# A change to a kernel

A Trainium2 kernel in raw Bass. Each change is traced through the code before it is run; then its result is given, and at the end why.

## The inputs

The reference program's inputs, by name, type and shape:

~~~text
x: float32 [8, 128, 128]
ctx_1024: float32 [8, 120, 128]
mask_BxSxS2_bf0: bool [8, 128, 120]
L0_attn_ln_g: float32 [128]
L0_attn_ln_b: float32 [128]
L0_attn_w_qkvb: float32 [128, 512]
L0_attn_b_qkvb: float32 [512]
L0_attn_w_out: float32 [128, 128]
L0_attn_b_out: float32 [128]
L0_xattn_Wq: float32 [128, 1024]
L0_xattn_Wk: float32 [128, 1024]
L0_xattn_Wv: float32 [128, 1024]
L0_xattn_Wr: float32 [128, 1024]
L0_xattn_ub_w: float32 [64]
L0_xattn_vb_w: float32 [64]
L0_xattn_head_w: float32 [128, 16]
L0_xattn_Wo: float32 [1024, 128]
L0_xattn_ln_g: float32 [128]
L0_xattn_ln_b: float32 [128]
L0_ffn_Wg: float32 [128, 8]
L0_ffn_W1: float32 [8, 128, 176]
L0_ffn_W2: float32 [8, 128, 176]
L0_ffn_W3: float32 [8, 176, 128]
L0_ffn_Ws1: float32 [128, 352]
L0_ffn_Ws2: float32 [128, 352]
L0_ffn_Ws3: float32 [352, 128]
~~~

## The kernel

This version passes the check below. Parts that the changes do not touch are left out, as marked.

~~~python
import concourse.bass as bass
from concourse import mybir
from contextlib import ExitStack
B, T, C = 8, 128, 128
NH, DH = 16, 8
CH = 32
NC = T // CH
J = 120
XH, DK = 16, 64
PAIRS = XH // 2
# ... lines 11 to 17 stand in the diff
HCH = EXP + EXP // 2 + 3
BANK = 512
# ... lines 20 to 30 stand in the diff
    ctx = ExitStack()
    with ctx:
        def sb(name, shape, dt=fp32):
            return ctx.enter_context(nc.sbuf_tensor(name, shape, dt))
        def sem(name):
            return ctx.enter_context(nc.semaphore(name))
        hk = sb("hk", [128, PAIRS, B, J])
        hv = sb("hv", [J, B, XH * DK])
        xs = sb("xs", [128, B, C])
        qn = sb("qn", [128, B, C])
        qT = sb("qT", [128, B * T])
# ... lines 42 to 56 stand in the diff
        mv = sb("mv", [128, B, 2])
        rs = sb("rs", [128, B])
        var = sb("var", [128, B])
# ... lines 60 to 67 stand in the diff
        region = sb("region", [128, REGION])
        at = [0]
        def cut(*shape, p=128):
            n = 1
            for s in shape:
                n *= s
            assert at[0] + n <= REGION, at[0] + n
            a = region[0:p, at[0]:at[0] + n]
            at[0] += n
            names = "abcd"[:len(shape)]
            if len(shape) == 1:
                return a
            return a.rearrange(f"p ({' '.join(names)}) -> p {' '.join(names)}",
                               **dict(zip(names, shape)))
# ... lines 82 to 96 left out
        ctxT_s = cut(B, J)
        sq = z.rearrange("p b t -> p (b t)")
        attT = sq
# ... lines 100 to 113 stand in the diff
        hid = cut(HCH, GT)
        gact = cut(4, GT)
        y3 = cut(B, C)
# ... lines 117 to 119 left out
        ps = ctx.enter_context(nc.psum_tensor("ps", [128, 8, BANK], fp32))
        ld = {n: sem("ld_" + n) for n in
# ... lines 122 to 155 left out
        mask_ready = sem("mask_ready")
        relb_ps = sem("relb_ps")
        relb_ready = sem("relb_ready")
        x2_ps = sem("x2_ps")
        qn_ready = sem("qn_ready")
        qnT_ps = sem("qnT_ps")
        qT_ready = sem("qT_ready")
# ... lines 163 to 171 stand in the diff
        pT_ps = sem("pT_ps")
        pT_ready = sem("pT_ready")
# ... lines 174 to 181 stand in the diff
        z3_ready = sem("z3_ready")
        z3T_ps = sem("z3T_ps")
        z3T_ready = sem("z3T_ready")
        route_ps = sem("route_ps")
        logits_ready = sem("logits_ready")
        route_sub = sem("route_sub")
        route_exp = sem("route_exp")
        up_ps = sem("up_ps")
        act_ready = sem("act_ready")
        hid_ready = sem("hid_ready")
        down_ps = sem("down_ps")
        down_used = sem("down_used")
        stored = sem("stored")
        vec = sem("vec")
        pool_own = sem("pool_own")
# ... lines 197 to 217 stand in the diff
            for h in range(2):
                sp.dma_start(xs[:, h * GB:(h + 1) * GB, :],
                             x[h * GB:(h + 1) * GB, :, :].rearrange("b t c -> t b c")).then_inc(ld[f"x{h}"], 16)
            sp.dma_start(ident[:, :], consts[:, 0:128]).then_inc(ld["ident"], 16)
            sp.dma_start(wqkvb_s, w_qkvb).then_inc(ld["wqkvb"], 16)
            sp.dma_start(same_head[:, :], consts[:, 128:256]).then_inc(ld["same"], 16)
            sp.dma_start(sel.rearrange("p a b -> p (a b)"), consts[:, 256:256 + DH * 128]).then_inc(ld["sel"], 16)
            sp.dma_start(rows_s[:, :, :].rearrange("p a c -> p (a c)"),
                         rows.rearrange("a c -> (a c)").partition_broadcast(128)).then_inc(ld["rows"], 16)
            sp.dma_start(WrT_s[:, :, :], WrT).then_inc(ld["Wr"], 16)
            sp.dma_start(ctxT_s, ctxT).then_inc(ld["ctx"], 16)
# ... lines 229 to 241 stand in the diff
            for b in range(B):
                sp.wait_ge(down_used, 3 * (b + 1))
                sp.dma_start(out[b, :, :], y3[:, b, :]).then_inc(stored, 16)
            sp.wait_ge(stored, 16 * B)
        @block.gpsimd
        def _(pool):
            nc.gpsimd.memset(neg_half[:, :], -0.5).then_inc(pool_own, 1)
            pool.wait_ge(pool_own, 1)
            def inverse_roots(i, g):
                pool.wait_ge(var_ready, i + 1)
                nc.gpsimd.tensor_tensor(rs[:, g * GB:(g + 1) * GB], var[:, g * GB:(g + 1) * GB],
                                        neg_half[:, 0:GB], ALU.pow).then_inc(rs_ready, 1)
# ... lines 254 to 263 left out
            nc.gpsimd.tensor_tensor(kkv[:, :, 0:T - 1], kv[:, :, 0:T - 1], kv[:, :, 1:T],
                                    ALU.mult).then_inc(kk_ready, 1)
            pool.wait_ge(ld["rows"], 16)
            nc.gpsimd.tensor_tensor(xs[:, :, :], xs[:, :, :],
                                    rows_s[:, 0:1, :].to_broadcast([128, B, C]), ALU.add).then_inc(base_ready, 1)
            pool.wait_ge(ld["mask"], 16)
# ... lines 270 to 278 stand in the diff
            act.wait_ge(ld["cols"], 16)
            for h in range(2):
                act.wait_ge(zT_ps, h + 1)
                nc.scalar.activation(nT[:, h * GT:(h + 1) * GT], ps[:, h, :], ACT.Identity,
                                     scale=cols_s[:, 0:1], bias=cols_s[:, 1:2]).then_inc(nT_ready, 1)
            for h in range(2):
                act.wait_ge(k_ps, h + 1)
                nc.scalar.activation(sq[:, h * GT:(h + 1) * GT], ps[:, 2 + h, :], ACT.Square,
                                     bias=cols_s[:, 3:4]).then_inc(sq_ready, 1)
                nc.scalar.activation(kT[:, h * GT:(h + 1) * GT], ps[:, 2 + h, :], ACT.Identity,
                                     bias=cols_s[:, 3:4]).then_inc(kT_ready, 1)
# ... lines 290 to 332 left out
            for h in range(2):
                act.wait_ge(beta_ps, h + 1)
                nc.scalar.activation(beta[:, h * GT:(h + 1) * GT], ps[:, 6 + h, :], ACT.Tanh,
                                     bias=small[:, 0:1], scale=0.5).then_inc(beta_ready, 1)
            spread_out(kx, 0, 1)
            for h in range(2):
                act.wait_ge(v_ps, h + 1)
                nc.scalar.activation(vT[:, h * GT:(h + 1) * GT], ps[:, h, :], ACT.Identity,
                                     bias=cols_s[:, 4:5]).then_inc(v_ready, 1)
# ... lines 342 to 345 left out
            for h in range(2):
                act.wait_ge(q_ps, h + 1)
                nc.scalar.activation(qT[:, h * GT:(h + 1) * GT], ps[:, 6 + h, :], ACT.Identity,
                                     bias=cols_s[:, 2:3]).then_inc(q_ready, 1)
# ... lines 350 to 352 left out
            for r in range(2):
                nc.scalar.activation(relb[:, r:XH:2], ps[:, 6 + r, r:XH:2], ACT.Copy).then_inc(relb_ready, 1)
# ... lines 355 to 361 left out
            att_out(1)
            chunk_out(3)
            att_out(2)
# ... lines 365 to 441 stand in the diff
            norms = [0]
            def own(ins):
                ins.then_inc(vec, 1)
                count[0] += 1
            def settle():
                dve.wait_ge(vec, count[0])
# ... lines 448 to 526 left out
            for t in range(T):
# ... lines 528 to 543 left out
                if s == CH - 1:
                    dve.wait_ge(scan_step, done + (3 if t < T - 1 else 2))
                    dve.wait_ge(spread_ev, 4 * c + 4)
                    nc.vector.tensor_tensor(qx[:, c % 2, :, :, :], hist[:, :, :, 0:DH], qx[:, c % 2, :, :, :],
                                            ALU.mult).then_inc(scan_done, 1)
            dve.wait_ge(base_ready, 1)
            for g in range(NG):
                b0, b1 = g * GB, (g + 1) * GB
                dve.wait_ge(x2_ps, g + 1)
                own(nc.vector.tensor_tensor(xs[:, b0:b1, :], xs[:, b0:b1, :],
                                            ps[:, g, :].rearrange("p (b c) -> p b c", b=GB), ALU.add))
                settle()
                stats(xs, b0, b1)
                aggregate(b0, b1)
# ... lines 558 to 580 stand in the diff
                elif stage == 2:
                    variance(b0, b1)
                elif stage == 3:
                    normalise(qn, qn, b0, b1, 7 + 2 * g)
                elif stage == 4:
                    settle()
                    own(nc.vector.tensor_tensor(qn[:, b0:b1, :], qn[:, b0:b1, :],
                                                rows_s[:, 1:2, :].to_broadcast([128, GB, C]), ALU.mult))
                elif stage == 5:
                    settle()
                    own(nc.vector.tensor_tensor(qn[:, b0:b1, :], qn[:, b0:b1, :],
                                                rows_s[:, 2:3, :].to_broadcast([128, GB, C]), ALU.add))
                elif stage == 6:
                    settle()
                    own(nc.vector.tensor_tensor(xs[:, b0:b1, :], xs[:, b0:b1, :], qn[:, b0:b1, :], ALU.add))
                elif stage == 7:
                    settle()
                    stats(xs, b0, b1)
                elif stage == 8:
                    aggregate(b0, b1)
                elif stage == 9:
                    variance(b0, b1)
                else:
                    normalise(qn, xs, b0, b1, 8 + 2 * g, z3_ready)
# ... lines 605 to 611 stand in the diff
                top1 = rt[:, 3, :, 0:1].to_broadcast([128, GB, EXP])
                top2 = rt[:, 3, :, 1:2].to_broadcast([128, GB, EXP])
                settle()
                if stage == 0:
                    dve.wait_ge(logits_ready, g + 1)
                    for b in range(GB):
                        own(nc.vector.max(rt[:, 3, b, :], rt[:, 0, b, :]))
                elif stage == 1:
                    nc.vector.tensor_tensor(rt[:, 1, :, :], logit, top1, ALU.subtract).then_inc(route_sub, 1)
# ... lines 621 to 639 left out
                elif stage == 9:
                    dve.wait_ge(route_exp, g + 1)
# ... lines 642 to 649 left out
            ROUTE = 13
            def hidden(g, i):
                u = g * HCH + i
# ... lines 653 to 659 stand in the diff
                    u = b * 3 + m
                    bank = 4 + u % 3
                    dve.wait_ge(down_ps, u + 1)
                    if m == 0:
                        nc.vector.tensor_tensor(y3[:, b, :], ps[:, bank, 0:C], xs[:, b, :],
                                                ALU.add).then_inc(down_used, 1)
# ... lines 666 to 668 left out
                    for e in range(4):
# ... lines 670 to 673 left out
                        ins = nc.vector.scalar_tensor_tensor(
                            y3[:, b, :], ps[:, bank, e * C:(e + 1) * C], pw[:, b, ex:ex + 1],
                            y3[:, b, :], ALU.mult, ALU.add)
                        if e == 3:
# ... lines 678 to 728 stand in the diff
                    if stage < POST:
                        post(1, stage)
            logits(1)
# ... lines 732 to 740 left out
        def _(pe):
# ... lines 742 to 837 left out
            for b in range(B):
                ins = nc.tensor.transpose(ps[:, b // GB, (b % GB) * C:(b % GB + 1) * C],
                                          attT[:, b * T:(b + 1) * T], ident[:, :])
                if b % GB == GB - 1:
                    ins.then_inc(x2_ps, 1)
# ... lines 843 to 927 stand in the diff
                for bl in range(GB):
                    b = g * GB + bl
                    tok = slice(bl * T, (bl + 1) * T)
                    for m in range(3):
                        u = b * 3 + m
                        bank = 4 + u % 3
# ... lines 934 to 950 left out
                        ins.then_inc(down_ps, 1)
            queries(0)
# ... lines 953 to 1023 stand in the diff
            down(0)
            for i in range(HCH):
                up(1, i)
            down(1)
def _layout(i):
    import numpy as np
    a = {k: np.asarray(v) for k, v in i.items()}
    def heads(w):
        return np.ascontiguousarray(w.reshape(C, DK, XH).transpose(0, 2, 1).reshape(C, XH * DK))
# ... lines 1033 to 1042 stand in the diff
    sel = np.stack([same * (p[:, None] % DH == j) for j in range(DH)], 1).astype(np.float32)
    consts = np.concatenate([ident, same, sel.reshape(128, DH * 128)], 1)
    def up(w, ws):
        o = np.zeros((C, HCH, 128), np.float32)
        o[:, :EXP] = w[:, :, :128].transpose(1, 0, 2)
        for e in range(EXP):
            r = 64 * (e % 2)
            o[:, EXP + e // 2, r:r + REST] = w[e, :, 128:]
        o[:, 12] = ws[:, 0:128]
        o[:, 13] = ws[:, 128:256]
        o[:, 14, :SHID - 256] = ws[:, 256:]
        return o
# ... lines 1055 to 1064 left out
    cols = np.stack([a["L0_attn_ln_g"], a["L0_attn_ln_b"], bq[0], bq[1], bq[2], bq[3],
                     twice(a["L0_xattn_ub_w"]), twice(a["L0_xattn_vb_w"])], 1)
    rows = np.stack([a["L0_attn_b_out"], a["L0_xattn_ln_g"], a["L0_xattn_ln_b"]])
# ... lines 1068 to 1079 stand in the diff
def kernel(**inputs):
    import numpy as np
    import concourse.bacc as bacc
# ... lines 1083 to 1095 left out
~~~

## The check

Each version is built for the chip and then run in the instruction-level simulator with its race detector on. The run must end, and the outputs must be finite and agree with the reference within bounds. A version can fail by a data race, a semaphore race, a deadlock, NaN or inf, wrong values, a read of memory that it has not written, or a refusal by the build. The simulator fills memory that was never written with NaN and refuses most reads of bytes that still belong to an earlier tile.

## Change 1, to the kernel above

~~~diff
--- before.py
+++ after.py
@@ -11,7 +11,6 @@
 GB = 4
 NG = B // GB
 GT = GB * T
-NREL = T + J - 1
 EXP, HID = 8, 176
 REST = HID - 128
 SHID = 352
@@ -20,11 +19,12 @@
 LN_EPS = 1e-5
 NORM_EPS = 1e-6
 SCALE = float(C) ** -0.5
-NEG = -1.0e9
-def layer(nc, x, ctxT, maskT, w_qkvb, w_out, cols, rows, consts, Wq, Wk, Wv, WrT, Wo, head_w, rel_tab,
+NEG = -2.0 ** 60
+def layer(nc, x, ctxT, mask, w_qkvb, w_out, cols, rows, consts, Wq, Wk, Wv, WrT, Wo, head_w, rot_tab,
           Wg, W1, W2, W3, out):
     fp32 = mybir.dt.float32
     u8 = mybir.dt.uint8
+    bf16 = mybir.dt.bfloat16
     ALU = mybir.AluOpType
     ACT = mybir.ActivationFunctionType
     AX = mybir.AxisListType.X
@@ -42,15 +42,16 @@
         Wq_s = sb("Wq_s", [128, XH * DK])
         WrT_s = sb("WrT_s", [128, PAIRS, C])
         Wo_s = sb("Wo_s", [128, PAIRS, C])
-        rel_s = sb("rel_s", [128, NREL])
+        turn_s = sb("turn_s", [128, 2 * T + J])
         ident = sb("ident", [128, 128])
         same_head = sb("same_head", [128, 128])
         hw_s = sb("hw_s", [128, XH])
         Wg_s = sb("Wg_s", [128, EXP])
         rows_s = sb("rows_s", [128, 3, C])
         cols_s = sb("cols_s", [128, 8])
-        maskadd = sb("maskadd", [J, B, T])
-        mask_s = sb("mask_s", [J, B, T], u8)
+        maskadd = sb("maskadd", [128, B, J], bf16)
+        mask_s = sb("mask_s", [128, B, J], u8)
+        ident_b = sb("ident_b", [128, 128], bf16)
         small = sb("small", [128, 16])
         relb = sb("relb", [128, XH])
         st = sb("st", [128, B, 6])
@@ -60,8 +61,8 @@
         neg_half = sb("neg_half", [128, B])
         nmax = sb("nmax", [128, XH * B])
         rsum = sb("rsum", [128, XH * B])
-        gate = sb("gate", [128, GB, XH])
-        rden = sb("rden", [128, XH])
+        gate = sb("gate", [128, B, XH])
+        rden = sb("rden", [128, 2, GB])
         rt = sb("rt", [128, 12, GB, EXP])
         pw = sb("pw", [128, B, EXP])
         REGION = 26624
@@ -100,14 +101,12 @@
         kk = xn.rearrange("p b t -> p (b t)")
         gT = kk
         at[0] = 0
-        wrel = cut(T, GB * XH)
-        relT = cut(GB * XH, T, p=J)
-        hqu = cut(PAIRS, GT)
-        pbuf = cut(4, 4, J)
-        pT = cut(4, 4, T, p=J)
-        osc = cut(XH * DK)
-        oT = cut(PAIRS, T)
-        at[0] = 0
+        hqu = cut(4, GT)
+        wsw = cut(2, GT)
+        wrot = cut(4, GT)
+        pbuf = cut(4, GB, J)
+        pT = cut(4, GB, T, p=J)
+        oT = cut(2, GB, T)
         W1_s = cut(HCH, 128)
         W2_s = cut(HCH, 128)
         W3_s = cut(HCH, C)
@@ -163,9 +162,10 @@
         hq_ps = sem("hq_ps")
         hq_ev = sem("hq_ev")
         w_ps = sem("w_ps")
-        w_ev = sem("w_ev")
-        rel_ps = sem("rel_ps")
-        rel_ev = sem("rel_ev")
+        w_swapped = sem("w_swapped")
+        w_sines = sem("w_sines")
+        w_cosines = sem("w_cosines")
+        w_ready = sem("w_ready")
         s_ps = sem("s_ps")
         max_ready = sem("max_ready")
         p_ready = sem("p_ready")
@@ -174,8 +174,8 @@
         o_ps = sem("o_ps")
         gate_ps = sem("gate_ps")
         gate_t = sem("gate_t")
-        osc_ready = sem("osc_ready")
-        oT_ps = sem("oT_ps")
+        identb_ready = sem("identb_ready")
+        p_scaled = sem("p_scaled")
         oT_ready = sem("oT_ready")
         y_ps = sem("y_ps")
         y_ready = sem("y_ready")
@@ -197,21 +197,22 @@
         CTX_UNITS = [("k", g, p) for g in range(NG) for p in range(PAIRS)] + \
                     [("v", b, h) for b in range(B) for h in range(2)]
         CTX_SPLIT = 16
-        NU = GB * 4
-        TURN, VALUES = 2, 3
-        STEPS = NU + 7
-        SCALE_AT, OT_AT, Y_AT, SUM_AT = (5, 7), (7, 8), 9, 10
-        def due(i, at):
-            return (i - at) // 4 if i >= at and (i - at) % 4 == 0 and (i - at) // 4 < GB else None
-        def hq_bank(g, p):
-            return 4 + p % 4 if g == 0 else p % 3
-        def head(q4, h):
-            return 8 * (q4 // 2) + 2 * h + q4 % 2
+        NU = NG * XH
+        NP = NU // 2
+        SCORES, SCALED, TURN, VALUES, LAST = 3, 4, 5, 6, 7
+        STEPS = NU + LAST
+        HALF = XH - 1 + LAST
+        POST_AT = {HALF + 1: (0, 1), HALF + 2: (2,), HALF + 3: (3, 4), HALF + 4: (5, 6), HALF + 5: (7, 8),
+                   HALF + 6: (9,), HALF + 7: (10,)}
+        Z3_AT = HALF + 8
+        ROUTE_AT = Z3_AT + 1
+        UP_FROM = max(NU, Z3_AT + 1)
+        UP_EARLY = STEPS - UP_FROM
+        S_BANK, W_BANK, HQ_BANK, PT_BANK, O_BANK, Y_BANK, MISC = 0, 2, 3, 4, 5, 6, 7
+        def up_bank(u):
+            return 2 if u < 3 or u % 2 == 0 else 0
         def expert(m, e):
             return 2 * e + m - 1
-        HQ_EARLY = 4
-        UP_FROM = NU + 2
-        UP_EARLY = STEPS - UP_FROM
         block = ctx.enter_context(nc.Block())
         @block.sync
         def _(sp):
@@ -229,13 +230,13 @@
             sp.dma_start(Wk_s, Wk).then_inc(ld["Wk"], 16)
             sp.dma_start(Wv_s, Wv).then_inc(ld["Wv"], 16)
             sp.dma_start(wout_s, w_out).then_inc(ld["wout"], 16)
-            sp.dma_start(mask_s[:, :, :], maskT).then_inc(ld["mask"], 16)
+            sp.dma_start(mask_s[:, :, :], mask).then_inc(ld["mask"], 16)
             sp.dma_start(Wq_s[:, :], Wq).then_inc(ld["Wq"], 16)
-            sp.dma_start(rel_s[:, :], rel_tab).then_inc(ld["tail"], 16)
+            sp.dma_start(turn_s[:, :], rot_tab).then_inc(ld["tail"], 16)
             sp.dma_start(hw_s[:, :], head_w).then_inc(ld["tail"], 16)
             sp.dma_start(Wg_s[:, :], Wg).then_inc(ld["tail"], 16)
             sp.dma_start(Wo_s[:, :, :], Wo).then_inc(ld["Wo"], 16)
-            sp.wait_ge(rel_ps, NG * T // 8)
+            sp.wait_ge(x2_ps, NG)
             sp.dma_start(W1_s, W1).then_inc(ld["moe"], 16)
             sp.dma_start(W2_s, W2).then_inc(ld["moe"], 16)
             sp.dma_start(W3_s, W3).then_inc(ld["moe"], 16)
@@ -270,9 +271,16 @@
             nc.gpsimd.tensor_scalar(maskadd[:, :, :], mask_s[:, :, :], NEG, None, ALU.mult).then_inc(mask_ready, 1)
             for i in range(4, 6):
                 inverse_roots(i, i % 2)
-            for g in range(NG):
-                inverse_roots(6 + 2 * g, g)
-                inverse_roots(7 + 2 * g, g)
+            for k in range(NU):
+                pool.wait_ge(w_sines, k + 1)
+                pool.wait_ge(w_cosines, k + 1)
+                nc.gpsimd.tensor_tensor(wrot[:, k % 4, :], wrot[:, k % 4, :], wsw[:, k % 2, :],
+                                        ALU.add).then_inc(w_ready, 1)
+                for stage in POST_AT.get(k, ()):
+                    if stage in (2, 9):
+                        inverse_roots(6 + stage // 9, 0)
+            for i in range(8, 10):
+                inverse_roots(i, 1)
         @block.scalar
         def _(act):
             act.dma_start(cols_s[:, :], cols).then_inc(ld["cols"], 16)
@@ -365,77 +373,80 @@
             att_out(3)
             def queries_out(g):
                 act.wait_ge(qnT_ps, g + 1)
-                nc.scalar.activation(qT[:, g * GT:(g + 1) * GT], ps[:, 2 + g, :], ACT.Copy).then_inc(qT_ready, 1)
-            def hq_out(g, p):
-                act.wait_ge(hq_ps, g * PAIRS + p + 1)
-                nc.scalar.activation(hqu[:, p, :], ps[:, hq_bank(g, p), :], ACT.Identity,
+                nc.scalar.activation(qT[:, g * GT:(g + 1) * GT], ps[:, MISC if g else W_BANK, :],
+                                     ACT.Copy).then_inc(qT_ready, 1)
+            def hq_out(pair):
+                act.wait_ge(hq_ps, pair + 1)
+                if pair >= 4:
+                    act.wait_ge(s_ps, 2 * (pair - 4) + 2)
+                nc.scalar.activation(hqu[:, pair % 4, :], ps[:, HQ_BANK, :], ACT.Identity,
                                      scale=SCALE, bias=small[:, 1:2]).then_inc(hq_ev, 1)
+            def swap(k):
+                n = k % XH
+                act.wait_ge(w_ps, k + 1)
+                if k >= 2:
+                    act.wait_ge(w_ready, k - 1)
+                for r in (0, 64):
+                    ins = nc.scalar.activation(wsw[r:r + 64, k % 2, :], ps[64 - r:128 - r, W_BANK, :],
+                                               ACT.Identity, bias=relb[64 - r:128 - r, n:n + 1])
+                ins.then_inc(w_swapped, 1)
+            def exponentials(k):
+                act.wait_ge(max_ready, k + 1)
+                if k >= 4:
+                    act.wait_ge(pT_ps, k - 3)
+                for b in range(GB):
+                    c = GB * k + b
+                    ins = nc.scalar.activation(pbuf[:, k % 4, b, :], ps[:, S_BANK + k % 2, b * J:(b + 1) * J],
+                                               ACT.Exp, bias=nmax[:, c:c + 1], accum_out=rsum[:, c:c + 1])
+                ins.then_inc(p_ready, 1)
+            def outputs_out(pair):
+                act.wait_ge(o_ps, 2 * pair + 2)
+                if pair >= 2:
+                    act.wait_ge(y_ps, pair - 1)
+                nc.scalar.activation(oT[:, pair % 2, :, :], ps[:, O_BANK, :].rearrange("p (b i) -> p b i", b=GB),
+                                     ACT.Copy).then_inc(oT_ready, 1)
             def z3_out(g):
                 act.wait_ge(z3T_ps, g + 1)
-                nc.scalar.activation(qT[:, g * GT:(g + 1) * GT], ps[:, 4, :], ACT.Copy).then_inc(z3T_ready, 1)
+                nc.scalar.activation(qT[:, g * GT:(g + 1) * GT], ps[:, MISC, :], ACT.Copy).then_inc(z3T_ready, 1)
             def gate_act(g, i):
                 u = g * HCH + i
                 act.wait_ge(up_ps, u + 1)
                 if u >= 4:
                     act.wait_ge(hid_ready, u - 3)
-                nc.scalar.activation(gact[:, u % 4, :], ps[:, (u % 2) * 2, :], ACT.Silu).then_inc(act_ready, 1)
+                nc.scalar.activation(gact[:, u % 4, :], ps[:, up_bank(u), :], ACT.Silu).then_inc(act_ready, 1)
+            def route_exponentials(g):
+                act.wait_ge(route_sub, g + 1)
+                nc.scalar.activation(rt[:, 2, :, :], rt[:, 1, :, :], ACT.Exp).then_inc(route_exp, 1)
+            nc.scalar.activation(ident_b[:, :], ident[:, :], ACT.Copy).then_inc(identb_ready, 1)
             queries_out(0)
-            for p in range(PAIRS):
-                hq_out(0, p)
+            hq_out(0)
             queries_out(1)
-            for g in range(NG):
-                if g:
-                    for p in range(2 * HQ_EARLY, PAIRS):
-                        hq_out(g, p)
-                act.wait_ge(relb_ready, 2)
-                for n in range(XH):
-                    act.wait_ge(w_ps, g * XH + n + 1)
-                    nc.scalar.activation(
-                        wrel.rearrange("p i (b n) -> p b i n", n=XH)[:, :, :, n],
-                        ps[:, n % 4, :].rearrange("p (b i) -> p b i", b=GB),
-                        ACT.Identity, bias=relb[:, n:n + 1]).then_inc(w_ev, 1)
-                if g:
+            for s in range(STEPS):
+                if SCORES <= s < NU + SCORES:
+                    exponentials(s - SCORES)
+                if s < NU:
+                    swap(s)
+                if s == 1:
+                    act.wait_ge(gate_ps, 1)
+                    nc.scalar.activation(gate[:, :, :], ps[:, MISC, 0:B * XH].rearrange("p (b n) -> p b n", b=B),
+                                         ACT.Tanh, scale=0.5).then_inc(gate_t, 1)
+                if s % 2 == 1 and (s + 1) // 2 < NP:
+                    hq_out((s + 1) // 2)
+                if s >= VALUES and (s - VALUES) % 2 == 1 and s - VALUES < NU:
+                    outputs_out((s - VALUES) // 2)
+                if s == Z3_AT:
                     z3_out(0)
-                act.wait_ge(gate_ps, g + 1)
-                nc.scalar.activation(gate[:, :, :],
-                                     ps[:, 7, 128:128 + GB * XH].rearrange("p (b n) -> p b n", b=GB),
-                                     ACT.Tanh, scale=0.5).then_inc(gate_t, 1)
-                for i in range(STEPS):
-                    k = g * NU + i
-                    if i < NU:
-                        b, q4 = k // 4, k % 4
-                        act.wait_ge(max_ready, k + 1)
-                        if k >= 4:
-                            act.wait_ge(pT_ps, k - 3)
-                        for h in range(4):
-                            n = b * XH + head(q4, h)
-                            ins = nc.scalar.activation(pbuf[:, k % 4, h, :], ps[:, i % 3, h * J:(h + 1) * J],
-                                                       ACT.Exp, bias=nmax[:, 4 * k + h:4 * k + h + 1],
-                                                       accum_out=rsum[:, n:n + 1])
-                        ins.then_inc(p_ready, 1)
-                    if g == 1 and i == 9:
-                        act.wait_ge(route_sub, 1)
-                        nc.scalar.activation(rt[:, 2, :, :], rt[:, 1, :, :], ACT.Exp).then_inc(route_exp, 1)
-                    for h in range(2):
-                        if (bl := due(i, OT_AT[h])) is not None:
-                            b = g * GB + bl
-                            act.wait_ge(oT_ps, 2 * b + h + 1)
-                            nc.scalar.activation(oT[:, 4 * h:4 * h + 4, :],
-                                                 ps[:, 7, :].rearrange("p (a i) -> p a i", a=4),
-                                                 ACT.Copy).then_inc(oT_ready, 1)
-                    if g == 0 and NU <= i < NU + HQ_EARLY:
-                        hq_out(1, 2 * (i - NU))
-                        hq_out(1, 2 * (i - NU) + 1)
-                    if g == 1 and i >= UP_FROM:
-                        gate_act(0, i - UP_FROM)
+                if s == ROUTE_AT + 2:
+                    route_exponentials(0)
+                if s >= UP_FROM:
+                    gate_act(0, s - UP_FROM)
             for i in range(UP_EARLY, HCH):
                 gate_act(0, i)
             z3_out(1)
             for i in range(HCH):
                 gate_act(1, i)
                 if i == 3:
-                    act.wait_ge(route_sub, 2)
-                    nc.scalar.activation(rt[:, 2, :, :], rt[:, 1, :, :], ACT.Exp).then_inc(route_exp, 1)
+                    route_exponentials(1)
         @block.vector
         def _(dve):
             count = [0]
@@ -558,23 +569,48 @@
                 variance(b0, b1)
             for g in range(NG):
                 normalise(qn, xs, g * GB, (g + 1) * GB, 5 + g, qn_ready)
-            def scale_half(b, h):
-                bl, hs = b % GB, slice(8 * h, 8 * h + 8)
-                own(nc.vector.reciprocal(rden[:, hs], rsum[:, b * XH + 8 * h:b * XH + 8 * h + 8]))
+            def maximum(k):
+                dve.wait_ge(s_ps, k + 1)
+                nc.vector.tensor_reduce(nmax[:, GB * k:GB * k + GB],
+                                        ps[:, S_BANK + k % 2, 0:GB * J].rearrange("p (b j) -> p b j", b=GB),
+                                        AX, ALU.max, negate=True).then_inc(max_ready, 1)
+            def denominators(k):
+                dve.wait_ge(p_ready, k + 1)
+                own(nc.vector.reciprocal(rden[:, k % 2, :], rsum[:, GB * k:GB * k + GB]))
+            def gate_over_denominator(k):
+                g, n = k // XH, k % XH
                 settle()
-                own(nc.vector.tensor_tensor(gate[:, bl, hs], gate[:, bl, hs], rden[:, hs], ALU.mult))
+                own(nc.vector.tensor_tensor(rden[:, k % 2, :], rden[:, k % 2, :],
+                                            gate[:, g * GB:(g + 1) * GB, n], ALU.mult))
+            def scale_rows(k):
                 settle()
-                dve.wait_ge(o_ps, 4 * b + 2 * h + 2)
-                if b >= 1:
-                    dve.wait_ge(oT_ps, 2 * (b - 1) + h + 1)
-                nc.vector.tensor_tensor(
-                    osc[:, h * BANK:(h + 1) * BANK].rearrange("p (n d) -> p n d", d=DK),
-                    ps[:, 5 + h, :].rearrange("p (n d) -> p n d", d=DK),
-                    gate[:, bl, hs].unsqueeze(2).to_broadcast([128, 8, DK]), ALU.mult).then_inc(osc_ready, 1)
+                nc.vector.tensor_tensor(pbuf[:, k % 4, :, :], pbuf[:, k % 4, :, :],
+                                        rden[:, k % 2, :].unsqueeze(2).to_broadcast([128, GB, J]),
+                                        ALU.mult).then_inc(p_scaled, 1)
+            def table(i):
+                return turn_s[:, i * T:(i + 1) * T].unsqueeze(1).to_broadcast([128, GB, T])
+            def sines(k):
+                n = k % XH
+                dve.wait_ge(w_ps, k + 1)
+                if k >= 4:
+                    dve.wait_ge(s_ps, k - 3)
+                nc.vector.scalar_tensor_tensor(wrot[:, k % 4, :].rearrange("p (b i) -> p b i", b=GB),
+                                               ps[:, W_BANK, :].rearrange("p (b i) -> p b i", b=GB),
+                                               relb[:, n:n + 1], table(0), ALU.add, ALU.mult).then_inc(w_sines, 1)
+            def cosines(k):
+                dve.wait_ge(w_swapped, k + 1)
+                v = wsw[:, k % 2, :].rearrange("p (b i) -> p b i", b=GB)
+                nc.vector.tensor_tensor(v, v, table(1), ALU.mult).then_inc(w_cosines, 1)
+            def turned_out(k):
+                dve.wait_ge(pT_ps, k + 1)
+                if k >= 4:
+                    dve.wait_ge(o_ps, k - 3)
+                nc.vector.tensor_copy(pT[:, k % 4, :, :], ps[0:J, PT_BANK, :].rearrange("p (b i) -> p b i", b=GB)
+                                      ).then_inc(pT_ready, 1)
             def post(g, stage):
                 b0, b1 = g * GB, (g + 1) * GB
                 if stage == 0:
-                    dve.wait_ge(y_ready, b1)
+                    dve.wait_ge(y_ready, g + 1)
                     stats(qn, b0, b1)
                 elif stage == 1:
                     aggregate(b0, b1)
@@ -605,7 +641,7 @@
             POST = 11
             def logits(g):
                 dve.wait_ge(route_ps, g + 1)
-                nc.vector.tensor_copy(rt[:, 0, :, :], ps[:, 4, 0:GB * EXP].rearrange("p (b e) -> p b e", b=GB)
+                nc.vector.tensor_copy(rt[:, 0, :, :], ps[:, MISC, 0:GB * EXP].rearrange("p (b e) -> p b e", b=GB)
                                       ).then_inc(logits_ready, 1)
             def route(g, stage):
                 logit = rt[:, 0, :, :]
@@ -653,7 +689,7 @@
                 dve.wait_ge(act_ready, u + 1)
                 if i == 0 and g:
                     dve.wait_ge(down_ps, g * GB * 3)
-                nc.vector.tensor_tensor(hid[:, i, :], gact[:, u % 4, :], ps[:, (u % 2) * 2 + 1, :],
+                nc.vector.tensor_tensor(hid[:, i, :], gact[:, u % 4, :], ps[:, up_bank(u) + 1, :],
                                         ALU.mult).then_inc(hid_ready, 1)
             def experts_sum(b):
                 for m in range(3):
@@ -678,51 +714,48 @@
                             ins.then_inc(down_used, 1)
                         else:
                             own(ins)
-            for g in range(NG):
-                if g:
-                    for stage in range(POST):
-                        post(0, stage)
-                dve.wait_ge(mask_ready, 1)
-                for i8 in range(T // 8):
-                    u = g * (T // 8) + i8
-                    dve.wait_ge(rel_ps, u + 1)
-                    nc.vector.tensor_tensor(
-                        relT[:, :, 8 * i8:8 * i8 + 8].rearrange("p (b n) i -> p i b n", b=GB),
-                        ps[0:J, i8 % 4, :].rearrange("p (i b n) -> p i b n", i=8, b=GB),
-                        maskadd[:, g * GB:(g + 1) * GB, 8 * i8:8 * i8 + 8]
-                        .rearrange("p b i -> p i b").unsqueeze(3).to_broadcast([J, 8, GB, XH]),
-                        ALU.add).then_inc(rel_ev, 1)
-                if g:
+            def attended(g):
+                b0, b1 = g * GB, (g + 1) * GB
+                dve.wait_ge(y_ps, (g + 1) * PAIRS)
+                nc.vector.tensor_tensor(qn[:, b0:b1, :], qn[:, b0:b1, :],
+                                        ps[:, Y_BANK, :].rearrange("p (b c) -> p b c", b=GB),
+                                        ALU.add).then_inc(y_ready, 1)
+            dve.wait_ge(ld["tail"], 48)
+            dve.wait_ge(relb_ready, 2)
+            for s in range(STEPS):
+                if SCORES <= s < NU + SCORES:
+                    maximum(s - SCORES)
+                k = s - SCALED
+                scaling = 0 <= k < NU
+                if s == SCALED:
+                    dve.wait_ge(gate_t, 1)
+                    own(nc.vector.tensor_scalar(gate[:, :, :], gate[:, :, :], 0.5, 0.5, ALU.mult, ALU.add))
+                if scaling:
+                    denominators(k)
+                if s < NU:
+                    sines(s)
+                if scaling:
+                    gate_over_denominator(k)
+                if s < NU:
+                    cosines(s)
+                if scaling:
+                    scale_rows(k)
+                if TURN <= s < NU + TURN:
+                    turned_out(s - TURN)
+                if s == HALF:
+                    attended(0)
+                for stage in POST_AT.get(s, ()):
+                    post(0, stage)
+                if s == ROUTE_AT:
                     logits(0)
-                dve.wait_ge(gate_t, g + 1)
-                own(nc.vector.tensor_scalar(gate[:, :, :], gate[:, :, :], 0.5, 0.5, ALU.mult, ALU.add))
-                settle()
-                for i in range(STEPS):
-                    k = g * NU + i
-                    if i < NU:
-                        dve.wait_ge(s_ps, k + 1)
-                        nc.vector.tensor_reduce(nmax[:, 4 * k:4 * k + 4],
-                                                ps[:, i % 3, 0:4 * J].rearrange("p (h j) -> p h j", h=4),
-                                                AX, ALU.max, negate=True).then_inc(max_ready, 1)
-                    if TURN <= i < NU + TURN:
-                        kt = k - TURN
-                        dve.wait_ge(pT_ps, kt + 1)
-                        if kt >= 4:
-                            dve.wait_ge(o_ps, kt - 3)
-                        nc.vector.tensor_copy(pT[:, kt % 4, :, :],
-                                              ps[0:J, 3 + kt % 2, :].rearrange("p (h i) -> p h i", h=4)
-                                              ).then_inc(pT_ready, 1)
-                    for h in range(2):
-                        if (bl := due(i, SCALE_AT[h])) is not None:
-                            scale_half(g * GB + bl, h)
-                    if (bl := due(i, SUM_AT)) is not None:
-                        b = g * GB + bl
-                        dve.wait_ge(y_ps, b + 1)
-                        nc.vector.tensor_tensor(qn[:, b, :], qn[:, b, :], ps[:, 7, 0:C], ALU.add).then_inc(y_ready, 1)
-                    if g and 2 <= i < 2 + ROUTE:
-                        route(0, i - 2)
-                    if g and i >= UP_FROM:
-                        hidden(0, i - UP_FROM)
+                for stage in (2 * (s - ROUTE_AT - 1), 2 * (s - ROUTE_AT - 1) + 1):
+                    if 0 <= stage < ROUTE:
+                        route(0, stage)
+                if s >= UP_FROM:
+                    hidden(0, s - UP_FROM)
+            for stage in range(2 * (STEPS - ROUTE_AT - 1), ROUTE):
+                route(0, stage)
+            attended(1)
             for i in range(UP_EARLY, HCH):
                 hidden(0, i)
                 for stage in (2 * (i - UP_EARLY), 2 * (i - UP_EARLY) + 1):
@@ -843,85 +876,92 @@
             def queries(g):
                 for bl in range(GB):
                     pe.wait_ge(qn_ready, g * GB + bl + 1)
-                    ins = nc.tensor.transpose(ps[:, 2 + g, bl * T:(bl + 1) * T], qn[:, g * GB + bl, :], ident[:, :])
+                    ins = nc.tensor.transpose(ps[:, MISC if g else W_BANK, bl * T:(bl + 1) * T],
+                                              qn[:, g * GB + bl, :], ident[:, :])
                 ins.then_inc(qnT_ps, 1)
-            def hq_project(g, p):
-                back = 4 if g == 0 else 3
-                if p >= back:
-                    pe.wait_ge(hq_ev, g * PAIRS + p - back + 1)
-                nc.tensor.matmul(ps[:, hq_bank(g, p), :], Wq_s[:, p * 128:(p + 1) * 128],
+            def hq_project(pair):
+                g, p = pair // PAIRS, pair % PAIRS
+                if pair:
+                    pe.wait_ge(hq_ev, pair)
+                nc.tensor.matmul(ps[:, HQ_BANK, :], Wq_s[:, p * 128:(p + 1) * 128],
                                  qT[:, g * GT:(g + 1) * GT], start=True, stop=True).then_inc(hq_ps, 1)
-            def scores(g, i):
-                k = g * NU + i
-                b, q4 = k // 4, k % 4
-                bl = b % GB
-                if i >= 3:
-                    pe.wait_ge(p_ready, k - 2)
-                for h in range(4):
-                    n = head(q4, h)
-                    r = 64 * (n % 2)
-                    nc.tensor.matmul(ps[:, i % 3, h * J:(h + 1) * J], relT[:, bl * XH + n, :],
-                                     ident[0:J, 0:J], is_transpose=True, start=True, stop=False)
-                    ins = nc.tensor.matmul(ps[:, i % 3, h * J:(h + 1) * J],
-                                           hqu[r:r + 64, n // 2, bl * T:(bl + 1) * T],
-                                           hk[r:r + 64, n // 2, b, :], start=False, stop=True)
+            def relative(k):
+                n, r = k % XH, 64 * (k % 2)
+                pe.wait_ge(hq_ev, k // 2 + 1)
+                if k:
+                    pe.wait_ge(w_swapped, k)
+                    pe.wait_ge(w_sines, k)
+                nc.tensor.matmul(ps[:, W_BANK, :], WrT_s[r:r + 64, n // 2, :], hqu[r:r + 64, (k // 2) % 4, :],
+                                 start=True, stop=True).then_inc(w_ps, 1)
+            def scores(k):
+                g, n, r = k // XH, k % XH, 64 * (k % 2)
+                bank = S_BANK + k % 2
+                pe.wait_ge(w_ready, k + 1)
+                if k >= 2:
+                    pe.wait_ge(p_ready, k - 1)
+                nc.tensor.matmul(ps[:, bank, 0:GB * J], ident_b[:, :], maskadd[:, g * GB:(g + 1) * GB, :],
+                                 start=True, stop=False)
+                for bl in range(GB):
+                    tok = slice(bl * T, (bl + 1) * T)
+                    nc.tensor.matmul(ps[:, bank, bl * J:(bl + 1) * J], wrot[:, k % 4, tok], turn_s[:, 2 * T:],
+                                     start=False, stop=False)
+                    ins = nc.tensor.matmul(ps[:, bank, bl * J:(bl + 1) * J], hqu[r:r + 64, (k // 2) % 4, tok],
+                                           hk[r:r + 64, n // 2, g * GB + bl, :], start=False, stop=True)
                 ins.then_inc(s_ps, 1)
             def turn(k):
-                pe.wait_ge(p_ready, k + 1)
-                if k >= 2:
-                    pe.wait_ge(pT_ready, k - 1)
-                for h in range(4):
-                    ins = nc.tensor.transpose(ps[0:J, 3 + k % 2, h * T:(h + 1) * T], pbuf[:, k % 4, h, :],
+                pe.wait_ge(p_scaled, k + 1)
+                if k:
+                    pe.wait_ge(pT_ready, k)
+                for bl in range(GB):
+                    ins = nc.tensor.transpose(ps[0:J, PT_BANK, bl * T:(bl + 1) * T], pbuf[:, k % 4, bl, :],
                                               ident[:, :])
                 ins.then_inc(pT_ps, 1)
             def values(k):
-                b, q4 = k // 4, k % 4
+                g, n, r = k // XH, k % XH, 64 * (k % 2)
                 pe.wait_ge(pT_ready, k + 1)
-                if b >= 1 and q4 % 2 == 0:
-                    pe.wait_ge(osc_ready, 2 * (b - 1) + q4 // 2 + 1)
-                for h in range(4):
-                    n = head(q4, h)
-                    ins = nc.tensor.matmul(ps[:, 5 + n // 8, (n % 8) * DK:(n % 8 + 1) * DK],
-                                           pT[:, k % 4, h, :], hv[:, b, n * DK:(n + 1) * DK],
+                if k % 2 == 0 and k:
+                    pe.wait_ge(oT_ready, k // 2)
+                for bl in range(GB):
+                    ins = nc.tensor.matmul(ps[r:r + 64, O_BANK, bl * T:(bl + 1) * T],
+                                           hv[:, g * GB + bl, n * DK:(n + 1) * DK], pT[:, k % 4, bl, :],
                                            start=True, stop=True)
                 ins.then_inc(o_ps, 1)
-            def turn_outputs(b, h):
-                pe.wait_ge(osc_ready, 2 * b + h + 1)
-                if h:
-                    pe.wait_ge(oT_ready, 2 * b + h)
-                elif b:
-                    pe.wait_ge(y_ready, b)
-                if b % GB == 0:
-                    pe.wait_ge(gate_t, b // GB + 1)
-                for p in range(4):
-                    ins = nc.tensor.transpose(ps[:, 7, p * T:(p + 1) * T],
-                                              osc[:, (4 * h + p) * 128:(4 * h + p + 1) * 128], ident[:, :])
-                ins.then_inc(oT_ps, 1)
-            def last_product(b):
-                pe.wait_ge(oT_ready, 2 * b + 2)
-                for p in range(PAIRS):
-                    ins = nc.tensor.matmul(ps[:, 7, 0:C], oT[:, p, :], Wo_s[:, p, :],
-                                           start=(p == 0), stop=(p == PAIRS - 1))
+            def last_product(pair):
+                g, p = pair // PAIRS, pair % PAIRS
+                pe.wait_ge(oT_ready, pair + 1)
+                if g and p == 0:
+                    pe.wait_ge(y_ready, g)
+                for bl in range(GB):
+                    ins = nc.tensor.matmul(ps[:, Y_BANK, bl * C:(bl + 1) * C], oT[:, pair % 2, bl, :],
+                                           Wo_s[:, p, :], start=(p == 0 and bl == 0), stop=(p == PAIRS - 1))
                 ins.then_inc(y_ps, 1)
+            def gates():
+                for b in range(B):
+                    ins = nc.tensor.matmul(ps[:, MISC, b * XH:(b + 1) * XH], qT[:, b * T:(b + 1) * T], hw_s[:, :],
+                                           start=True, stop=True)
+                ins.then_inc(gate_ps, 1)
             def turn_z3(g):
                 for bl in range(GB):
                     pe.wait_ge(z3_ready, g * GB + bl + 1)
-                    ins = nc.tensor.transpose(ps[:, 4, bl * T:(bl + 1) * T], qn[:, g * GB + bl, :], ident[:, :])
+                    ins = nc.tensor.transpose(ps[:, MISC, bl * T:(bl + 1) * T], qn[:, g * GB + bl, :], ident[:, :])
                 ins.then_inc(z3T_ps, 1)
             def route(g):
                 pe.wait_ge(z3T_ready, g + 1)
                 for bl in range(GB):
                     b = g * GB + bl
-                    ins = nc.tensor.matmul(ps[:, 4, bl * EXP:(bl + 1) * EXP], qT[:, b * T:(b + 1) * T], Wg_s[:, :],
+                    ins = nc.tensor.matmul(ps[:, MISC, bl * EXP:(bl + 1) * EXP], qT[:, b * T:(b + 1) * T], Wg_s[:, :],
                                            start=True, stop=True)
                 ins.then_inc(route_ps, 1)
             def up(g, i):
                 u = g * HCH + i
-                if u >= 2:
-                    pe.wait_ge(hid_ready, u - 1)
-                nc.tensor.matmul(ps[:, (u % 2) * 2, :], W1_s[:, i, :], qT[:, g * GT:(g + 1) * GT],
+                if u:
+                    pe.wait_ge(hid_ready, u if u < 3 else u - 1)
+                if u == 3:
+                    pe.wait_ge(p_ready, NU)
+                bank = up_bank(u)
+                nc.tensor.matmul(ps[:, bank, :], W1_s[:, i, :], qT[:, g * GT:(g + 1) * GT],
                                  start=True, stop=True)
-                nc.tensor.matmul(ps[:, (u % 2) * 2 + 1, :], W2_s[:, i, :], qT[:, g * GT:(g + 1) * GT],
+                nc.tensor.matmul(ps[:, bank + 1, :], W2_s[:, i, :], qT[:, g * GT:(g + 1) * GT],
                                  start=True, stop=True).then_inc(up_ps, 1)
             def down(g):
                 pe.wait_ge(hid_ready, (g + 1) * HCH)
@@ -953,71 +993,40 @@
             pe.wait_ge(ld["Wq"], 16)
             pe.wait_ge(ld["Wo"], 16)
             pe.wait_ge(ld["tail"], 48)
+            pe.wait_ge(identb_ready, 1)
+            pe.wait_ge(mask_ready, 1)
             pe.wait_ge(qT_ready, 1)
-            for p in range(PAIRS):
-                hq_project(0, p)
+            hq_project(0)
             queries(1)
-            pe.wait_ge(qT_ready, 2)
-            for g in range(NG):
-                if g:
-                    for p in range(2 * HQ_EARLY, PAIRS):
-                        hq_project(g, p)
-                    pe.wait_ge(pT_ready, g * NU)
-                pe.wait_ge(hq_ev, (g + 1) * PAIRS)
-                for n in range(XH):
-                    r = 64 * (n % 2)
-                    if n >= 4:
-                        pe.wait_ge(w_ev, g * XH + n - 3)
-                    nc.tensor.matmul(ps[:, n % 4, :], WrT_s[r:r + 64, n // 2, :], hqu[r:r + 64, n // 2, :],
-                                     start=True, stop=True).then_inc(w_ps, 1)
-                if g:
+            for s in range(STEPS):
+                if SCORES <= s < NU + SCORES:
+                    scores(s - SCORES)
+                if s < NU:
+                    relative(s)
+                if s == 1:
+                    pe.wait_ge(qT_ready, 2)
+                    gates()
+                if TURN <= s < NU + TURN:
+                    turn(s - TURN)
+                if s % 2 == 1 and (s + 1) // 2 < NP:
+                    hq_project((s + 1) // 2)
+                if s >= LAST and (s - LAST) % 2 == 1:
+                    last_product((s - LAST) // 2)
+                if VALUES <= s < NU + VALUES:
+                    values(s - VALUES)
+                if s == Z3_AT:
                     turn_z3(0)
-                pe.wait_ge(w_ev, (g + 1) * XH)
-                for i in range(T):
-                    if i % 8 == 0 and i >= 32:
-                        pe.wait_ge(rel_ev, g * (T // 8) + i // 8 - 3)
-                    ins = nc.tensor.matmul(ps[0:J, (i // 8) % 4, (i % 8) * 64:(i % 8 + 1) * 64],
-                                           rel_s[:, T - 1 - i:T - 1 - i + J], wrel[:, i, :],
-                                           start=True, stop=True)
-                    if i % 8 == 7:
-                        ins.then_inc(rel_ps, 1)
-                if g:
+                if s == ROUTE_AT:
                     route(0)
-                    pe.wait_ge(y_ready, g * GB)
-                for bl in range(GB):
-                    b = g * GB + bl
-                    ins = nc.tensor.matmul(ps[:, 7, 128 + bl * XH:128 + (bl + 1) * XH],
-                                           qT[:, b * T:(b + 1) * T], hw_s[:, :], start=True, stop=True)
-                ins.then_inc(gate_ps, 1)
-                pe.wait_ge(rel_ev, (g + 1) * (T // 8))
-                if g:
-                    pe.wait_ge(logits_ready, 1)
-                for i in range(STEPS):
-                    k = g * NU + i
-                    if i < NU:
-                        scores(g, i)
-                    if TURN <= i < NU + TURN:
-                        turn(k - TURN)
-                    if VALUES <= i < NU + VALUES:
-                        values(k - VALUES)
-                    for h in range(2):
-                        if (bl := due(i, OT_AT[h])) is not None:
-                            turn_outputs(g * GB + bl, h)
-                    if (bl := due(i, Y_AT)) is not None:
-                        last_product(g * GB + bl)
-                    if g == 0 and NU <= i < NU + HQ_EARLY:
-                        if i == NU:
-                            pe.wait_ge(p_ready, NU)
-                        hq_project(1, 2 * (i - NU))
-                        hq_project(1, 2 * (i - NU) + 1)
-                    if g == 1 and i >= UP_FROM:
-                        if i == UP_FROM:
-                            pe.wait_ge(ld["moe"], 48)
-                            pe.wait_ge(p_ready, NG * NU)
-                            pe.wait_ge(pT_ready, NG * NU)
-                        up(0, i - UP_FROM)
+                if s == UP_FROM:
+                    pe.wait_ge(ld["moe"], 48)
+                    pe.wait_ge(w_swapped, NU)
+                    pe.wait_ge(w_sines, NU)
+                if s >= UP_FROM:
+                    up(0, s - UP_FROM)
             for i in range(UP_EARLY, HCH):
                 up(0, i)
+            pe.wait_ge(logits_ready, 1)
             turn_z3(1)
             route(1)
             pe.wait_ge(logits_ready, 2)
@@ -1033,10 +1042,11 @@
     def by_pair(w):
         return np.ascontiguousarray(w.reshape(DK, PAIRS, 2, C).transpose(2, 0, 1, 3).reshape(128, PAIRS, C))
     freq = (1.0 / 10000.0 ** (np.arange(0, C, 2, dtype=np.float32) / np.float32(C))).astype(np.float32)
-    pos = np.arange(T - 1, -J, -1).astype(np.float32)
-    ang = pos[:, None] * freq[None, :]
-    emb = np.stack([np.sin(ang) * np.float32(0.1 * C), np.cos(ang) * np.float32(0.1 * C)], -1)
-    rel = np.ascontiguousarray(emb.reshape(NREL, C).T.astype(np.float32))
+    ang = freq.astype(np.float64)[:, None] * np.arange(T)[None, :]
+    sin, cos = np.sin(ang), np.cos(ang)
+    key = 0.1 * C * np.concatenate([cos, sin])[:, :J]
+    rot = np.concatenate([np.concatenate([sin, sin]), np.concatenate([cos, -cos]), key], 1).astype(np.float32)
+    halves = np.concatenate([np.arange(0, C, 2), np.arange(1, C, 2)])
     p = np.arange(128)
     ident = (p[:, None] == p[None, :]).astype(np.float32)
     same = (p[:, None] // DH == p[None, :] // DH).astype(np.float32)
@@ -1068,12 +1078,12 @@
     return {
         "x": a["x"],
         "ctxT": np.ascontiguousarray(a["ctx_1024"].transpose(2, 0, 1)),
-        "maskT": np.ascontiguousarray(a["mask_BxSxS2_bf0"].transpose(2, 0, 1)),
+        "mask": np.ascontiguousarray(a["mask_BxSxS2_bf0"].transpose(1, 0, 2)),
         "w_qkvb": a["L0_attn_w_qkvb"], "w_out": a["L0_attn_w_out"], "cols": cols, "rows": rows,
         "consts": consts,
         "Wq": heads(a["L0_xattn_Wq"]), "Wk": heads(a["L0_xattn_Wk"]), "Wv": heads(a["L0_xattn_Wv"]),
-        "WrT": by_pair(np.ascontiguousarray(a["L0_xattn_Wr"].T)),
-        "Wo": by_pair(a["L0_xattn_Wo"]), "head_w": a["L0_xattn_head_w"], "rel_tab": rel,
+        "WrT": by_pair(np.ascontiguousarray(a["L0_xattn_Wr"][halves].T)),
+        "Wo": by_pair(a["L0_xattn_Wo"]), "head_w": a["L0_xattn_head_w"], "rot_tab": rot,
         "Wg": a["L0_ffn_Wg"], "W1": up(a["L0_ffn_W1"], a["L0_ffn_Ws1"]),
         "W2": up(a["L0_ffn_W2"], a["L0_ffn_Ws2"]), "W3": w3,
     }
~~~

### Trace

1. Hunks in order.
   - Constants: NREL goes, NEG becomes -2**60, and the arguments become `mask` and `rot_tab`.
   - SBUF: `turn_s`, bf16 `maskadd` and `ident_b`, `gate`, `rden`.
   - Region cuts: `hqu, wsw, wrot, pbuf, pT, oT`, with one `at[0] = 0` gone.
   - Semaphores: `w_swapped, w_sines, w_cosines, w_ready, identb_ready, p_scaled`.
   - Schedule constants and the bank map.
   - SP: the weight wait is now `x2_ps`. Pool: an add per head.
   - ACT, DVE and PE: one loop over 39 steps. Up banks follow `up_bank`.
   - Host: rotation tables, `halves`, mask layout.

2. Constants. NU=32, NP=16, STEPS=39, HALF=22. POST_AT covers 23 to 29, Z3_AT=30, ROUTE_AT=31, UP_FROM=32, UP_EARLY=7.

3. Does the region fit?
   - Step buffers: hqu 2048, wsw 3072, wrot 5120, pbuf 7040, pT 9088, oT 10112 (running totals).
   - Weights: three times 1920 gives 15872. Then hid 7680 gives 23552, gact 25600, y3 26624.
   - `assert at[0] + n <= REGION` holds with equality at 26624. Lines 117 to 119 are left out.
   - Outside the region, `turn_s` adds 516 bytes, `ident_b` 256 and `gate` 256. `maskadd` drops from 4096 to 1920 bytes, so the total shrinks.

4. Can the weight DMA overwrite live attention data? It writes 10112 to 15872 after `sp.wait_ge(x2_ps, NG)`. On PE the x2 transposes stand directly before `def queries`, and only `queries(0)` precedes the new section, so every earlier PE read is issued before them. The Trainium skill (TensorE page) states that matmuls complete in order. `attT` comes from ACT after the scan products. The step buffers and `hid` are disjoint from the weights. Some earlier cuts are left out, but the printed chain closes the question.

5. Does the rotation give the old values?
   - The old column for (i, j) has position i-j, with sin on even and cos on odd channels.
   - `halves` puts ws on rows 0-63 and wc on rows 64-127.
   - `sines` gives ws·sin i and wc·sin i. `swap` then `cosines` gives wc·cos i on top and -ws·cos i below.
   - Against `key` = [cos j; sin j] the sum is ws·sin(i-j) + wc·cos(i-j), with the factor 0.1C kept.
   - `relb` has the row order of WrT's columns, so it is permuted too.
   The identity holds.

6. Mask. `transpose(1, 0, 2)` gives [128, 8, 120]. -2**60 is exact in bf16, and zero products stay zero. The first matmul has `start=True` over 480 columns and the later ones `start=False`, so they accumulate. Exp of about -2**60 is 0; a fully masked row gives equal finite values. PE waits `mask_ready` and `identb_ready`. No NaN arises.

7. First trips.
   - PE: `hq_project(0)` in bank 3 after `qT_ready` 1, then `queries(1)` in bank 7. The old code wrote bank 7 with pair 3 after that same wait.
   - s=0: `relative(0)` needs `hq_ev` 1. ACT swaps; DVE does sines and cosines; Pool adds.
   - s=1: `relative(1)` needs `w_swapped` 1 and `w_sines` 1. Gates need `qT_ready` 2, incremented before ACT's loop.
   - s=3: `scores(0)` needs `w_ready` 1, then maximum, then exponentials.
   - s=4: `gate_t` 1 is there, the gate is made, and p is scaled.
   - s=5 turn(0), s=6 values(0), s=7 values(1) and `outputs_out(0)` with `o_ps` 2, s=8 last_product(0) with `oT_ready` 1.
   No wait looks ahead.

8. Slot reuse.
   - hqu: `s_ps` 2(pair-4)+2 covers the scores, and the relatives issued earlier on PE.
   - wrot: `s_ps` k-3. wsw: `w_ready` k-1. pbuf: `pT_ps` k-3. pT: `o_ps` k-3. oT: `y_ps` pair-1.
   - rden: can `denominators(k+2)` overtake the read in `scale_rows(k)`, which does not count in `vec`? DVE runs `turned_out(k)` at step k+5, waiting on `pT_ps` k+1, and that turn waited `p_scaled` k+1. `denominators(k+2)` is at step k+6, so it is ordered.
   - The reads of rden after its writes have `settle()` before them.

9. Middle, s=22 to 31.
   - At 22 PE runs last_product(7), giving `y_ps` 8; `attended(0)` increments `y_ready`.
   - last_product(8) at 24 waits for it.
   - Pool at k=24 runs `inverse_roots(6, 0)` after its add, needing `var_ready` 7 from DVE's step 24. Stage 3 at 25 needs `rs_ready` 7. At 28 stage 9 uses index 7.
   - z3 goes to bank 7 at 30. Its gate values were read before `gate_t`, which DVE waited for.
   - The qT half it replaces was last read by hq pair 7 and the gates, both earlier on PE.

10. Accumulation bits. In Y_BANK only p=0, bl=0 has start. The Trainium skill (PSUM page) says this clears the bank's bits and later clear columns overwrite, so bl=1 to 3 start correctly and accumulate over eight pairs. In O_BANK each half has its own quadrants, and its four products are single matmuls.

11. End, s=32 to 38.
   - up(0,0) takes banks 2 and 3 after `w_swapped` 32 and `w_sines` 32; hq pair 15 was evacuated before relative(30).
   - u=1 and 2 wait `hid_ready` 1 and 2.
   - u=3 uses banks 0 and 1 after `p_ready` 32, which ACT reaches at 34.
   - u=4 needs hid 3 for bank 2 and waits 3; u=5 needs 4 and waits 4.
   - Route stages 0 to 12 fit in 32 to 38. The exponential is at 33 and stage 9 at 36.
   - `attended(1)` precedes post(1) in eight hidden trips, room for 16 stages against 11.
   - down(0) follows z3 of group 1, so banks 4 to 6 have been read.

12. Operands. Pool touches only SBUF. `sines` has one PSUM tensor. The swap reads partitions 64-127 and writes 0-63, with bias at the input's start; dim 0 steps one row. The mask matmul has a [4,120] moving operand and 480 output columns, equal counts.

13. Is there a bank conflict in W_BANK? `swap` has `act.wait_ge(w_ps, k + 1)` and `sines` has `dve.wait_ge(w_ps, k + 1)`. Nothing orders the ACT read against the DVE read of bank 2. The Trainium skill (PSUM page) says such a read pair collides on silicon. Both are reads with no write between them: relative(k+1) waits for both. A detector of conflicting data accesses has nothing to report, while one that models bank reads would. That remains open.

14. Weighing. Slots, values, bits and waits close on every path traced. The riskiest new access is the double read of bank 2. Its data order is closed by `pe.wait_ge(w_swapped, k)` and `pe.wait_ge(w_sines, k)`, and only a read-against-read bank check would reject it. The forecast is a pass, with that bank conflict as the main alternative.

Verdict before the run: it passes the check (chance of passing: 73 in 100).

### Result

The version failed with a data race.

~~~text
PsumBankConflict: PSUM bank conflict (core 0): Activation READ(ps) and the earlier DVE READ(ps) both use PSUM bank 2, partitions 64-95, and nothing orders them: the earlier instruction is DVE instruction #617 and engine Activation is only synchronized with DVE instructions through #616.
Prior Instruction I-1954 : DVE TensorScalarPtr wait:S[w_ps]>=1 out=[dt.float32@region_set+3072:[[26624, 128], [1, 512]]] in=[dt.float32@ps_set+1024:[[4096, 128], [1, 512]], dt.float32@relb_set:[[16, 128], [1, 1]], dt.float32@turn_s_set:[[376, 128], [0, 4], [1, 128]]] op0=AluOpType.add reverse0=False op1=AluOpType.mult reverse1=False apply_transpose=False is_tensor_scalar_addr=False is_scalar_tensor_tensor=True is_tensor_tensor_scan=False negate_second_output=False  update:S[w_sines]++1
Current Instruction I-398 : ACT Activation wait:S[w_ps]>=1 out=[dt.float32@region_set+2048:[[26624, 64], [1, 512]]] in=[dt.float32@ps_set+263168:[[4096, 64], [1, 512]], dt.float32@relb_set+1024:[[16, 64], [1, 1]], 1, 0] func=ActivationFunctionType.Identity 
~~~

## Trying a fix

Step 13 found it: `swap(0)` and `sines(0)` both start on `w_ps` 1 and read `W_BANK` (2). DVE #617 is the sine product; Activation is synchronized through #616 only. The two reads need an order; the swap waiting on `w_sines` keeps cosines after both.

~~~diff
--- before.py
+++ after.py
@@ -384,5 +384,5 @@
             def swap(k):
                 n = k % XH
-                act.wait_ge(w_ps, k + 1)
+                act.wait_ge(w_sines, k + 1)
                 if k >= 2:
                     act.wait_ge(w_ready, k - 1)
~~~

`sines(k)` waited for `w_ps` k+1, so the new wait covers the matmul and the other read, and through DVE's `relb_ready` wait also the bias. Before `sines(k)` DVE needs only exponentials up to k-4, which ACT issues a step earlier, so no cycle forms. Later increments of `w_sines` come from the same engine in order. The risk is a fault later in the loop that this one hid. Chance of passing: 78 in 100.

The patched version stopped with an error in the simulator.

~~~text
RuntimeError: I-3210: start=False matmul into ps outside an open accumulation group in that PSUM bank (none started, already stopped, or the data belongs to another group): missing start=True?
~~~

### A second try, on top of the first

The first fault is gone: the run no longer reports the bank 2 reads, and one that they hid shows. I-3210 is a `start=False` product where its bank has no fitting open group; the message names no source line. In `scores` one mask product opens 480 columns, but the product of bl=0 has `stop=True`, so the next `wrot` product, bl=1, comes after the stop. This is the first such place in PE order, so likely I-3210. `last_product` has the same slip: at p=7 bl=0 stops and bl=1 to 3 go on; at p=0 bl=1 to 3 enter columns that the opening product did not write. Scores need one whole group per slice, as before the change. Outputs add over eight pairs, so they need one opening over all 512 columns and one stop.

~~~diff
--- before.py
+++ after.py
@@ -718,7 +718,7 @@
                 b0, b1 = g * GB, (g + 1) * GB
                 dve.wait_ge(y_ps, (g + 1) * PAIRS)
-                nc.vector.tensor_tensor(qn[:, b0:b1, :], qn[:, b0:b1, :],
-                                        ps[:, Y_BANK, :].rearrange("p (b c) -> p b c", b=GB),
-                                        ALU.add).then_inc(y_ready, 1)
+                nc.vector.tensor_copy(qn[:, b0:b1, :],
+                                      ps[:, Y_BANK, :].rearrange("p (b c) -> p b c", b=GB)
+                                      ).then_inc(y_ready, 1)
             dve.wait_ge(ld["tail"], 48)
             dve.wait_ge(relb_ready, 2)
@@ -900,8 +900,8 @@
                 if k >= 2:
                     pe.wait_ge(p_ready, k - 1)
-                nc.tensor.matmul(ps[:, bank, 0:GB * J], ident_b[:, :], maskadd[:, g * GB:(g + 1) * GB, :],
-                                 start=True, stop=False)
                 for bl in range(GB):
                     tok = slice(bl * T, (bl + 1) * T)
+                    nc.tensor.matmul(ps[:, bank, bl * J:(bl + 1) * J], ident_b[:, :], maskadd[:, g * GB + bl, :],
+                                     start=True, stop=False)
                     nc.tensor.matmul(ps[:, bank, bl * J:(bl + 1) * J], wrot[:, k % 4, tok], turn_s[:, 2 * T:],
                                      start=False, stop=False)
@@ -932,7 +932,11 @@
                 if g and p == 0:
                     pe.wait_ge(y_ready, g)
+                if p == 0:
+                    nc.tensor.matmul(ps[:, Y_BANK, :], ident[:, :], qn[:, g * GB:(g + 1) * GB, :],
+                                     start=True, stop=False)
                 for bl in range(GB):
                     ins = nc.tensor.matmul(ps[:, Y_BANK, bl * C:(bl + 1) * C], oT[:, pair % 2, bl, :],
-                                           Wo_s[:, p, :], start=(p == 0 and bl == 0), stop=(p == PAIRS - 1))
+                                           Wo_s[:, p, :], start=False,
+                                           stop=(p == PAIRS - 1 and bl == GB - 1))
                 ins.then_inc(y_ps, 1)
             def gates():
~~~

Each score slice now opens, adds twice and stops before the next one opens. In `Y_BANK` the identity product brings `qn` in as the opener, so `attended` copies instead of adding it again; `qn_ready` orders that read and `y_ps` the copy. The sum is unchanged. The risks are a checker that wants a stop on every output slice before the copy, and later faults, since the loop has not yet run to its end. Chance of passing: 72 in 100.

The patched version passed the check.

The pass confirms both patches together, not each hunk. The first patch orders the two reads. The second makes the groups well formed for the check; by the PSUM page the chip's sums did not need it. Between engines they add no order beyond one read before the other; this was not run on a chip. "need one opening over all 512 columns" and "one whole group per slice" overstate: by the words of the message, one start and one late `stop` per bank could serve. The wide mask product and `attended`'s add are given up. "needs only exponentials up to k-4" is false: `relative(k)` also needs `w_swapped` k.

## Why change 1 failed

The rule, from the first message and the Trainium skill's PSUM page, is that two engines may not access one bank × quadrant unordered, reads included. Before the change ACT alone read the `w` product.

The result could be wrong on a chip too: the PSUM page measured ScalarE-read against VectorE-read raising `PSUM_COLLISION`, with wrong data returned. This kernel was not run on a chip.

The second message gives its own rule: a `start=False` product has to fall inside a group that is open in its bank. Before the change each score slice had its own start and stop, and each `b` had one output group, stopped by its last product. The PSUM page measured no effect of `last_mm` on hardware, so an early stop alone would not change the sums on a chip.

The trace in hindsight. Step 13 found the exact pair and noted that "Both are reads with no write between them". It left "open" whether the detector models bank reads, and the forecast then went to a pass. The check's wording does not settle that, but the PSUM page that the step itself cited includes reads against reads. With both waits printed as `w_ps`, a failure was the better forecast.

Step 14 was right that `pe.wait_ge(w_swapped, k)` and `pe.wait_ge(w_sines, k)` close the data order. They order PE's next write after both reads and say nothing about one read against the other, so its claim that the waits "close on every path traced" did not hold for this pair. Step 7 listed "ACT swaps; DVE does sines and cosines" without asking what orders the two.

Step 14's claim about "bits" holds for the written bits but passed over the second fault. Steps 6 and 10 followed `start` and the written bits, which do give the right sums, but not where `stop=True` falls. A version with the read pair ordered still failed on that.

The region total of 26624, the added bytes, the slot waits and the step numbers recount correctly.

To carry over. When a change makes two engines access one PSUM bank, even if both only read, find a wait that orders one access against the other on every shared quadrant. Between two reads, the writer's later waits on both readers do not supply it. When one start opens a bank for several slices, check also that no `start=False` product of the group comes after its stop, since the simulator refuses that even where the sums would be right.
